# A change to a kernel

A Trainium2 kernel in raw Bass. Each change is traced through the code before it is run; then its result is given, and at the end why.

## The inputs

From the reference program:

~~~python
kernel_name = 'mk_audio_tower_d2_tok_audfeat256_r4_0ecc2e'
~~~

The reference program's inputs, by name, type and shape:

~~~text
x: float32 [8, 4, 750]
L0_tok_conv_w: float32 [9, 4, 4, 3]
L0_tok_conv_b: float32 [9, 4]
L0_tok_bn_gamma: float32 [9, 4]
L0_tok_bn_beta: float32 [9, 4]
L0_tok_bn_mean: float32 [9, 4]
L0_tok_bn_var: float32 [9, 4]
L0_tok_out_w: float32 [64, 4, 1]
L0_tok_out_b: float32 [64]
L0_attn_Q: float32 [8, 32, 64]
L0_attn_K: float32 [8, 32, 64]
L0_attn_VO: float32 [8, 64, 64]
L0_ffn_gate_w: float32 [64, 8]
L0_ffn_gate_b: float32 [8]
L0_ffn_w1: float32 [8, 64, 256]
L0_ffn_b1: float32 [8, 256]
L0_ffn_w2: float32 [8, 256, 64]
L0_ffn_b2: float32 [8, 64]
L1_attn_pos_phases: float32 [4096, 32]
L1_attn_window_deltas: float32 [5]
L1_attn_mc_w: float32 [64, 64]
L1_attn_mc_b: float32 [64]
L1_attn_hop_w1: float32 [96, 64]
L1_attn_hop_b1: float32 [64]
L1_attn_hop_w2: float32 [64, 132]
L1_attn_hop_b2: float32 [132]
L1_attn_cpe_w: float32 [64, 32]
L1_attn_cpe_b: float32 [32]
L1_attn_ve_w: float32 [64, 64]
L1_attn_ve_b: float32 [64]
L1_attn_kce_w: float32 [64, 64]
L1_attn_kce_b: float32 [64]
L1_attn_ksk_w1: float32 [128, 64]
L1_attn_ksk_b1: float32 [64]
L1_attn_ksk_w2: float32 [64, 32]
L1_attn_ksk_b2: float32 [32]
L1_attn_sg_w1: float32 [64, 32]
L1_attn_sg_b1: float32 [32]
L1_attn_sg_w2: float32 [32, 1]
L1_attn_sg_b2: float32 [1]
L1_attn_ln_g: float32 [64]
L1_attn_ln_b: float32 [64]
L1_attn_out_w: float32 [64, 64]
L1_attn_out_b: float32 [64]
L1_ffn_router_w1: float32 [64, 32]
L1_ffn_router_b1: float32 [32]
L1_ffn_router_w2: float32 [32, 6]
L1_ffn_router_b2: float32 [6]
L1_ffn_expert_w1: float32 [6, 64, 64]
L1_ffn_expert_b1: float32 [6, 64]
L1_ffn_expert_w2: float32 [6, 64, 64]
L1_ffn_expert_b2: float32 [6, 64]
L1_ffn_expert_w3: float32 [6, 64, 64]
L1_ffn_expert_b3: float32 [6, 64]
~~~

## The kernel

This version passes the check below. Parts that the changes do not touch are left out, as marked.

~~~python
from contextlib import ExitStack
import concourse.bass as bass
import numpy as np
from concourse import mybir
F32 = mybir.dt.float32
BF16 = mybir.dt.bfloat16
U32 = mybir.dt.uint32
ALU = mybir.AluOpType
ACT = mybir.ActivationFunctionType
AX = mybir.AxisListType.X
B, CIN, L, D = 8, 4, 750, 64
NP, NJ, R = 4, 6, 125
NT, NG = NP * NJ, NP * NJ * 2
HALF = L // 2
# ... lines 15 to 35 left out
NBIAS = 861
def build(nc, t, out):
    with ExitStack() as ctx:
# ... lines 39 to 41 left out
        psum = ctx.enter_context(nc.psum_tensor("psum", [128, 8, 512], F32))
        bank = [psum[:, i, :] for i in range(8)]
# ... lines 44 to 47 left out
        XT = sb("XT", [128, NP * L])
# ... lines 49 to 56 left out
        bias = sb("bias", [128, NBIAS])
# ... lines 58 to 60 left out
        big = sb("big", [128, 2])
        WCOLS = [("gw", 16), ("hop1", 128), ("hop2", 264), ("wta", 320), ("ksk1", 128), ("ksm", 128), ("sg1", 64), ("ksk2", 64), ("sg2", 2), ("outw", 128),
                 ("rw1", 64), ("rw2", 12), ("b1", 16), ("b2", 4), ("e1b", 3), ("e2b", 6), ("kb", 1), ("sgb1", 1),
                 ("hopb", 1), ("rb1", 1), ("lng", 1), ("lnb", 1)]
        wall = sb("wall", [128, sum(n for _, n in WCOLS)])
        W, at = {}, 0
# ... lines 67 to 75 left out
        ASIZE = 37660
        arena = sb("arena", [128, ASIZE])
        def view(at, shape, dt=F32, parts=128):
            n = int(np.prod(shape))
            w = n if dt != BF16 else (n + 1) // 2
            assert at + w <= ASIZE, (at, shape)
            v = arena[0:parts, at:at + w]
            if dt != F32:
                v = v.bitcast(dt)
            if len(shape) > 1:
                dims = [f"d{i}" for i in range(len(shape))]
                v = v.rearrange(f"p ({' '.join(dims)}) -> p {' '.join(dims)}", **dict(zip(dims[1:], shape[1:])))
            return v, at + w
        Fw, at = view(0, [NB * KT, 160], parts=96)
        Wout1, at = view(at, [NS * B, D], parts=97)
        Wout = Wout1[0:96]
        P4, at = view(at, [256], parts=4)
        W96, at = view(at, [256], parts=96)
        xc1, at = view(at, [SEG], parts=97)
        xc = xc1[0:96]
        xs, at = view(at, [SEG], parts=96)
        xr, at = view(at, [SEG], parts=96)
        bmask, at = view(at, [B], parts=96)
        m24, at = view(at, [NS * B], parts=96)
        R4, at = view(at, [96], parts=4)
        bn, at = view(at, [3, NB], parts=96)
        ppt, at = view(at, [NJ * R], parts=PP)
        phases, at = view(at, [NJ * PP + WN], parts=R)
        ppx, at = view(at, [NJ, PP], parts=R)
        qload, at = view(at, [2, 2, 192])
        voload, at = view(at, [2, 4, D])
        early = [("hop1b", 128), ("kskb", 128), ("kcet", 128), ("kce", 64), ("kb1", 1), ("kceb", 1)]
        wearly, at = view(at, [sum(n for _, n in early)])
# ... lines 109 to 115 left out
        assert at <= ASIZE - 3 * 768
        PPF = sb("PPF", [128, L])
        QH, at = view(0, [B, 2, L])
        KH, at = view(at, [B, 2, L])
        CT, at = view(at, [2, 4, L])
        PR, at = view(at, [4, 2, 2 * THIRD], parts=R)
        NS_, at = view(at, [3, THIRD], BF16)
        MX, at = view(at, [2, 2, 4], parts=R)
        M1, at = view(at, [2, 4], parts=R)
        MR, at = view(at, [2, 4], parts=R)
        NM, at = view(at, [2, 64], BF16, parts=R)
        MT, at = view(at, [2, 126], BF16, parts=12)
        RD, at = view(at, [2, 4], parts=R)
        OT, at = view(at, [8, D], parts=R)
        OC, at = view(at, [2, 8, D + 1], parts=R)
        RC, at = view(at, [2, 8], parts=R)
        OR, at = view(at, [D], parts=R)
        XSQ, at = view(at, [NJ, D], parts=R)
        lnb, at = view(at, [4, NJ], parts=R)
        LG, at = view(at, [NJ, E0], parts=R)
        LD, at = view(at, [NJ, E0], parts=R)
        EQ, at = view(at, [NJ, E0], parts=R)
        OH, at = view(at, [NJ, E0], parts=R)
        SO, at = view(at, [NJ + 1, E0], parts=R)
        PX, at = view(at, [NJ, E0], parts=R)
        r1, at = view(at, [9, NJ], parts=R)
        w1p, at = view(0, [4, F0])
        w2e, at = view(at, [E0, 2, D])
        XB, at = view(at, [4, 8, 128])
        XBT, at = view(at, [4, 2 * CH])
        HM, at = view(at, [2, 2, 2, 2 * CH])
        YT, at = view(at, [4, 2 * CH])
        msk = SQ[:, 0, :]
        mski = msk.bitcast(U32)
        assert at <= ASIZE - 3 * 768
        HG, at = view(0, [2 * L])
        KG, at = view(at, [2 * L])
        SG, at = view(at, [2 * L])
        CX, at = view(at, [2 * L])
        CV1 = at + NJ * 256
        CV, at = view(at, [3 * NJ, 2, 2, D], parts=R)
        TC1 = at + 2 * NJ * 128
        CS0 = at
        TC, at = view(at, [6 * NJ, PH, PP], parts=R)
        TK1 = at + NJ * 128
        TK, at = view(at, [3 * NJ, 2, 2, PP], parts=R)
        SC1 = at + 2 * NJ * 128
        SC, at = view(at, [6 * NJ, PH, PP], parts=R)
        SK1 = at + NJ * 128
        SK, at = view(at, [3 * NJ, 2, 2, PP], parts=R)
        both = 6 * NJ * PH * PP + 3 * NJ * 4 * PP
        CS = arena[0:R, CS0:CS0 + 2 * both].rearrange("r (i n p) -> r i n p", i=2, p=PP)
        KS = arena[0:R, CS0 + 6 * NJ * PH * PP:CS0 + 6 * NJ * PH * PP + 2 * both]\
# ... lines 169 to 171 left out
        QF, at = view(at, [8, 2 * R])
        PT, at = view(at, [4, 4, PH, PP], parts=R)
        UV, at = view(at, [2, 4, PP], parts=R)
        UT, at = view(at, [4, 4, PP], parts=R)
        SM, at = view(at, [4, 2, 2, R], parts=R)
        ST, at = view(at, [2, NJ, 2, D])
        WS, at = view(at, [NG * PH], parts=R)
        WA, at = view(at, [4, NG * PH], parts=R)
        WE, at = view(at, [2 * NJ * PH, WN], parts=R)
        WX, at = view(at, [2 * NJ * PH, WN], parts=R)
        GA, at = view(at, [6, NG], parts=R)
        hdl, at = view(at, [WN], parts=R)
        WG, at = view(at, [NJ, 10], parts=R)
        pos1, at = view(at, [L])
        assert at <= ASIZE - 3 * 768, at
# ... lines 187 to 193 stand in the diff
        SEL, at = view(at, [3, 2, D])
        ramp, at = view(at, [3, 2])
        b3r, at = view(at, [D])
        GP, at = view(at, [2, NJ, 2, D], parts=R)
        RH, at = view(at, [2, L])
        GL, at = view(at, [2 * NJ, E1], parts=R)
        GE, at = view(at, [2 * NJ, E1], parts=R)
        GO, at = view(at, [2 * NJ, E1], parts=R)
        GC, at = view(at, [2 * NJ, E1], parts=R)
        GW, at = view(at, [2 * NJ, E1], parts=R)
# ... lines 204 to 209 stand in the diff
                S[n] = ctx.enter_context(nc.semaphore(n))
        sem(*[f"bank_full{i}" for i in range(8)], *[f"bank_free{i}" for i in range(8)])
        sem(*[f"{what}{k}" for k in range(4) for what in ("centred", "squared", "variance", "normed")])
        sem("dve_chain", "act_chain", "pool_chain", "rstd0")
        sem("zeroed", "dma_conv", "dma_weights", "consts", "w96", "conv_w", "bn_var", "bn_rstd",
            "conv_x", "vo_ready", "xbuf_zero",
            "ppt", "ppf", "trig_r", "trig_done")
# ... lines 217 to 223 stand in the diff
            "route1", "route1_ex", "route1_pad", "select", "shift_rows", "out_bias", "out_scaled", "stored")
        gathered = [S["gathered0"], S["gathered1"], S["gathered2"], S["gathered3"]]
        full = [S[f"bank_full{i}"] for i in range(8)]
        free = [S[f"bank_free{i}"] for i in range(8)]
        jobs = {}
        def take(pe, name):
            k = len(jobs)
            jobs[name] = k
            if k >= 8:
                pe.wait_ge(free[k % 8], k // 8)
            return bank[k % 8], full[k % 8]
        def filled(eng, name):
            k = jobs[name]
            eng.wait_ge(full[k % 8], k // 8 + 1)
            return bank[k % 8], free[k % 8]
        def emptied(eng, name):
            k = jobs[name]
            eng.wait_ge(free[k % 8], k // 8 + 1)
# ... lines 242 to 265 left out
        steps1 = [(p, th, ep) for p in range(NP) for th in range(2) for ep in range(3)]
# ... lines 267 to 270 left out
        todo = [("step", k) for k in range(len(steps1) + 3)]
# ... lines 272 to 275 left out
        for x in range(NT + 16):
# ... lines 277 to 302 left out
            for _ in range(PER if x >= FIRST else 0):
                k = todo[0][1]
                if x > gate_at[steps1[min(k, len(steps1) - 1)][0]] + 3:
# ... lines 306 to 358 left out
        def side_jobs(x):
# ... lines 360 to 363 left out
            if b > 0:
# ... lines 365 to 368 left out
                if s == 23:
                    found.append(("slots", b - 1))
# ... lines 371 to 375 left out
        before = [("proj", 0, 0, qk, th, a) for th in range(2) for qk in range(2) for a in range(2)]
# ... lines 377 to 379 left out
        after = [("out", b, j, h) for j in range(4, NJ) for h in range(2)]
# ... lines 381 to 451 left out
        def _(pe):
# ... lines 453 to 529 left out
            def ring(job):
# ... lines 531 to 584 left out
                elif kind == "pos":
                    b = job[1]
                    pe.wait_ge(S["onehot"], b + 1)
# ... lines 588 to 680 left out
            pe.wait_ge(S["w_late"], 16 * 3)
            def expert_in(e):
                emptied(pe, ("xbt", e, 0))
                emptied(pe, ("xbt", e, 1))
                for fh in range(2):
                    for nn in range(2):
                        for a in range(2):
                            r = slice(64 * a, 64 * a + 64)
                            ps, done = take(pe, ("h1", e, a, fh, nn))
# ... lines 690 to 692 left out
            def expert_out(e):
                for a in range(2):
                    for fh in range(2):
                        for nn in range(2):
                            emptied(pe, ("h1", e, a, fh, nn))
                for nn in range(2):
                    ps, done = take(pe, ("y", e, nn))
# ... lines 700 to 705 left out
            def expert_back(e):
                emptied(pe, ("y", e, 0))
                emptied(pe, ("y", e, 1))
                for h in range(2):
                    ps, done = take(pe, ("yb", e, h))
# ... lines 711 to 722 left out
            def hidden(p):
                for h in range(2):
                    emptied(pe, ("xt", 1, p, h))
                for th in range(2):
                    cols = slice(p * L + th * HALF, p * L + (th + 1) * HALF)
                    own = slice(p % 2 * L + th * HALF, p % 2 * L + (th + 1) * HALF)
                    for name, w in (("hop", W["hop1"]), ("sg", W["sg1"])):
                        ps, done = take(pe, (name, p, th))
                        pe.matmul(ps[0:w.shape[1], 0:HALF], w, XT[:, cols], start=True, stop=True).then_inc(done, 1)
                    if th == 0:
                        pe.wait_ge(S["cx"], p + 1)
                    ps, done = take(pe, ("ksk", p, th))
                    pe.matmul(ps[:, 0:HALF], W["ksk1"], XT[:, cols], start=True, stop=False)
                    pe.matmul(ps[:, 0:HALF], W["ksm"], CX[:, own], start=False, stop=True).then_inc(done, 1)
            def tokens(p, h):
                if h == 0:
                    for th in range(2):
                        emptied(pe, ("ksk", p, th))
                    pe.wait_ge(S["hop_act"], 2 * (p + 1))
                for i in range(NJ * p + 3 * h, NJ * p + 3 * h + 3):
                    cols = slice(i * R, (i + 1) * R)
                    own = slice((i - p // 2 * 2 * NJ) * R, (i - p // 2 * 2 * NJ + 1) * R)
                    ps, done = take(pe, ("tok", i))
                    pe.matmul(ps[0:R, 0:320], XT[:, cols], W["wta"], start=True, stop=True)
                    pe.matmul(ps[0:R, 320:384], KG[:, own], W["ksk2"], start=True, stop=True).then_inc(done, 1)
                    ps, done = take(pe, ("ao", i))
# ... lines 749 to 751 left out
            def gate_sums(p):
                pe.wait_ge(S["gate"], p + 1)
                for name, m in (("gcum", triu), ("gtot", ones)):
                    ps, done = take(pe, (name, p))
                    pe.matmul(ps[0:R, 0:2 * NJ], m[0:R, 0:R], GA[:, 0, 2 * NJ * p:2 * NJ * (p + 1)],
                              start=True, stop=True).then_inc(done, 1)
            def features(x):
# ... lines 759 to 762 left out
                for a in range(2):
                    ps, done = take(pe, ("qf", x, a))
                    pe.transpose(ps[:, 0:R], QQ[:, g + a, :], ident[0:R, 0:R])
                    pe.transpose(ps[:, R:2 * R], FF[:, g + a, :], ident[0:R, 0:R]).then_inc(done, 1)
            def masked(x):
                p, j = divmod(x, NJ)
                g = 2 * NJ * (p % 3) + 2 * j
                for k in range(2):
                    ps, done = take(pe, ("sm", x, k))
                    for a in range(2):
                        if k == 0:
                            emptied(pe, ("qf", x, a))
# ... lines 775 to 777 left out
                if j < NJ - 1:
                    ps, done = take(pe, ("state", x))
# ... lines 780 to 784 left out
            def retrieved(x):
                p, j = divmod(x, NJ)
                g = 2 * NJ * (p % 3) + 2 * j
                emptied(pe, ("sm", x, 0))
                emptied(pe, ("sm", x, 1))
                if j:
                    pe.wait_ge(S["state"], p * (NJ - 1) + j)
                ps, done = take(pe, ("ret", x))
# ... lines 793 to 800 left out
            def product(p):
                pe.wait_ge(S["out_scaled"], 1)
                for h in range(2):
                    emptied(pe, ("xt", 2, p, h))
                for h in range(2):
                    ps, done = take(pe, ("product", p, h))
                    for n in range(3):
                        c = p * L + (3 * h + n) * R
# ... lines 809 to 811 left out
            def router(p):
                if p == 0:
                    pe.wait_ge(S["w_late"], 16 * 11)
                for th in range(2):
                    emptied(pe, ("xt", 3, p, th))
                for th in range(2):
                    cols = slice(p * L + th * HALF, p * L + (th + 1) * HALF)
                    ps, done = take(pe, ("rh", p, th))
                    pe.matmul(ps[0:64, 0:HALF], W["rw1"], XT[:, cols], start=True, stop=True).then_inc(done, 1)
            def logit(p):
                for th in range(2):
                    emptied(pe, ("rh", p, th))
                ps, done = take(pe, ("lg", p))
# ... lines 825 to 828 left out
            def gates(p):
# ... lines 830 to 832 left out
                for th in range(2):
                    ps, done = take(pe, ("gt", p, th))
                    for n in range(3):
                        j = 3 * th + n
                        last = pe.transpose(ps[:, n * R:(n + 1) * R],
# ... lines 838 to 843 stand in the diff
                for a in range(2):
                    r = slice(64 * a, 64 * a + 64)
                    ps, done = take(pe, ("l1", k, a))
                    pe.matmul(ps[:, 0:HALF], e1w[r, ep, :], XT[r, cols], start=True, stop=True,
                              tile_position=(64 * a, 0)).then_inc(done, 1)
            def gate_spread(k):
                p, th, ep = steps1[k]
                emptied(pe, ("gt", p, th))
                for e in range(2):
                    r = slice(64 * e, 64 * e + 64)
                    ps, done = take(pe, ("gate", k, e))
                    pe.matmul(ps[:, 0:HALF], SEL[r, ep].rearrange("r a d -> r (a d)"),
                              GT[r, p % 2, th * HALF:(th + 1) * HALF], start=True, stop=True,
                              tile_position=(64 * e, 0)).then_inc(done, 1)
            def layer2(k):
                ep = steps1[k][2]
                for a in range(2):
                    emptied(pe, ("l1", k, a))
                out2 = [take(pe, ("l2", k, e)) for e in range(2)]
                for c in range(2):
                    for e in range(2):
                        r = slice(64 * e, 64 * e + 64)
                        ps, done = out2[e]
                        last = pe.matmul(ps[64 * c:64 * c + 64, 0:HALF], e2w[r, ep, :],
                                         H1[(2 * k + (c + e) % 2) % 4][r], start=True, stop=True,
                                         tile_position=(64 * e, 64 * c))
                        if c:
# ... lines 871 to 879 stand in the diff
                    pe.matmul(out3[e][0][r, 0:HALF], b3r[r], GT[r, p % 2, th * HALF:(th + 1) * HALF],
                              start=True, stop=False, tile_position=(64 * e, 64 * e))
                for ep in range(3):
                    for c in range(2):
                        for e in range(2):
                            r, o = slice(64 * e, 64 * e + 64), (c + e) % 2
                            ps, done = out3[e]
                            last = pe.matmul(ps[64 * o:64 * o + 64, 0:HALF], e3w[r, ep, c, :],
                                             H2[6 * (n % 2) + 2 * ep + c][r], start=(ep == 0 and c == 1),
                                             stop=(ep == 2), tile_position=(64 * e, 64 * o))
                            if ep == 2 and c:
                                last.then_inc(done, 1)
            def turned(n):
                emptied(pe, ("l3", n, 1))
                ps, done = take(pe, ("yt", n))
# ... lines 895 to 898 left out
            ps, done = take(pe, "out_bias")
            pe.matmul(ps[0:R, 0:128], QF[:, 0, 0:R], W["outw"], start=True, stop=True).then_inc(done, 1)
            for event in events:
# ... lines 902 to 915 left out
                elif kind == "retrieved":
                    retrieved(x)
                elif kind == "product":
                    product(event[2])
                elif kind == "router":
# ... lines 921 to 926 stand in the diff
                    if x < len(steps1):
                        layer1(x)
                    if 1 <= x <= len(steps1):
                        gate_spread(x - 1)
                        layer2(x - 1)
# ... lines 932 to 936 left out
        def _(sp):
# ... lines 938 to 969 left out
            sp.dma_start(w1p[0:64], t["L0_ffn_w1"][0:4].rearrange("e d f -> d e f")).then_inc(S["w_late"], 16)
            sp.dma_start(w1p[64:128], t["L0_ffn_w1"][4:8].rearrange("e d f -> d e f")).then_inc(S["w_late"], 16)
            sp.dma_start(w2e.rearrange("f e h d -> f (e h) d"),
                         t["L0_ffn_w2"].rearrange("e (h f) d -> f (e h) d", h=2)).then_inc(S["w_late"], 16)
            sp.wait_ge(S["scattered"], 16 * NG)
# ... lines 975 to 978 left out
            for e in range(4):
                emptied(sp, ("yb", e, 0))
                emptied(sp, ("yb", e, 1))
                sp.dma_start(ybuf[2 * e * ROWS:2 * (e + 1) * ROWS].rearrange("(r c) d -> r (c d)", r=128),
                             XB[:, e].rearrange("r c x -> r (c x)")).then_inc(S["y_stored"], 16)
            sp.wait_ge(S["late_zero"], 1)
            for a in range(2):
                r = slice(64 * a, 64 * a + 64)
                w2 = t["L1_ffn_expert_w2"].rearrange("(ep e) d h -> e d ep h", e=2)
                sp.dma_start(e1w[r].rearrange("d ep (e h) -> d (ep e) h", e=2),
                             t["L1_ffn_expert_w1"].rearrange("e d h -> d e h")).then_inc(S["w_late"], 16)
                sp.dma_start(e2w[r], w2[a]).then_inc(S["w_late"], 16)
                sp.dma_start(e3w[r].rearrange("d ep e h -> d (ep e) h"),
                             t["L1_ffn_expert_w3"].rearrange("e d h -> d e h")).then_inc(S["w_late"], 16)
                sp.dma_start(b3r[70 * a:70 * a + E1], t["L1_ffn_expert_b3"]).then_inc(S["w_late"], 16)
            for n in range(2 * NP):
                p, th = divmod(n, 2)
                emptied(sp, ("yt", n))
# ... lines 997 to 1001 left out
        def _(pool):
            n_ = [0]
            def link(ins):
                n_[0] += 1
                ins.then_inc(S["pool_chain"], 1)
                pool.wait_ge(S["pool_chain"], n_[0])
# ... lines 1008 to 1064 left out
            for job in order:
# ... lines 1066 to 1107 left out
                elif kind == "choose":
                    b = job[1]
                    pool.wait_ge(S["onehot"], b + 1)
# ... lines 1111 to 1119 left out
                elif kind == "slots":
# ... lines 1121 to 1133 left out
                elif kind == "scatter":
# ... lines 1135 to 1137 left out
                    pool.indirect_dma_start(out=xbuf, out_offset=bass.IndirectOffsetOnAxis(ap=slot_in[:, g:g + 1],
                                                                                           axis=0),
                                            in_=XN[:, p, j, a, :], in_offset=None, bounds_check=E0 * ROWS - 1,
                                            oob_is_err=False).then_inc(S["scattered"], 16)
            pool.memset(big[:, 0:1], 1.0e4).then_inc(S["big"], 1)
            pool.memset(big[:, 1:2], -1.0e4).then_inc(S["big"], 1)
# ... lines 1144 to 1151 left out
            pool.iota(out=pos1, pattern=[[1, L]], base=1, channel_multiplier=0,
# ... lines 1153 to 1161 left out
            for event in events:
# ... lines 1163 to 1170 left out
                elif kind == "room":
                    k = jobs[("ao", NT - 1)]
                    pool.wait_ge(full[k % 8], k // 8 + 1)
                    pool.memset(b3r, 0.0).then_inc(S["late_zero"], 1)
                    link(pool.memset(GP, 0.0))
                    for n in range(4):
                        link(pool.iota(out=ramp[32 * n:32 * n + 32], pattern=[[2, 3], [6 - 12 * (n // 2), 2]],
                                       base=7 * (n // 2), channel_multiplier=-1,
                                       allow_small_or_imprecise_dtypes=True))
# ... lines 1180 to 1185 stand in the diff
                ps, done = filled(act, ("conv", i))
                if i == 0:
                    act.wait_ge(S["w96"], 1)
                act.activation(xr, ps[0:96, 0:SEG], ACT.Relu, bias=W96[:, PAR + i:PAR + i + 1]).then_inc(done, 1)
                if i == 4:
                    for qk in range(2):
                        for a in range(2):
                            ps, done = filled(act, ("qkp", qk, a))
                            act.wait_ge(S["zeroed"], 1)
                            act.activation(qkp[:, a, qk, :], ps[:, 0:256], ACT.Copy).then_inc(done, 1)
                if i == 5:
                    ps, done = filled(act, "kcet")
                    act.activation(W["kcet"][0:64, 0:64], ps[0:64, 0:64], ACT.Copy)
                    act.activation(W["kcet"][0:64, 64:128], ps[0:64, 0:64], ACT.Copy).then_inc(done, 1)
                    ps2, done2 = filled(act, "kb")
                    act.activation(W["kb"], ps2[:, 0:1], ACT.Identity, bias=W["kb1"]).then_inc(done2, 1)
                    for h in range(2):
                        ps, done = filled(act, ("ppt", h))
                        act.activation(ppt[:, h * HALF:(h + 1) * HALF], ps[0:PP, 0:HALF], ACT.Copy)\
                           .then_inc(done, 1)
                if i == 6:
                    ps, done = filled(act, "ksm")
                    for a in range(2):
                        r = slice(64 * a, 64 * a + 64)
                        last = act.activation(W["ksm"][r, 64 * a:64 * a + 64], ps[r, 0:64], ACT.Copy)
                    last.then_inc(done, 1)
                    for h in range(2):
                        ps, done = filled(act, ("ppf", h))
                        act.activation(PPF[:, h * HALF:(h + 1) * HALF], ps[:, 0:HALF], ACT.Identity, bias=W["hopb"])\
                           .then_inc(done, 1)
            for n, (half, s) in enumerate(halves):
                if n % 2:
                    ps, done = filled(act, ("h0", half, s))
                    act.activation(H[:, :, 2 * s + half].rearrange("r p a d -> r a p d"),
                                   ps[0:R, :].rearrange("r (a p d) -> r a p d", a=2, p=NP), ACT.Copy).then_inc(done, 1)
# ... lines 1221 to 1228 left out
            def to_xt(k, p):
                for h in range(2):
                    ps, done = filled(act, ("xt", k, p, h))
                    act.activation(XT[:, p * L + h * HALF:p * L + (h + 1) * HALF], ps[:, 0:HALF], ACT.Copy)\
# ... lines 1233 to 1237 left out
            act.activation(trig[:, 0, :], trig[:, 0, :], ACT.Sin, bias=halfpi[0:R, :], scale=-1.0)\
               .then_inc(S["trig_done"], 1)
            to_xt(0, 0)
            def projected(job):
# ... lines 1242 to 1244 left out
                act.activation((QH if qk == 0 else KH)[:, p + NP * a, g, th * HALF:(th + 1) * HALF],
                               ring_bank[k % RB][:, 0:HALF], ACT.Copy,
# ... lines 1247 to 1254 left out
            def ctx_out(m):
# ... lines 1256 to 1259 left out
                act.activation(CT[:, b % 2, hp, th * THIRD:(th + 1) * THIRD], ctx_bank[:, 0:THIRD], ACT.Copy)\
                   .then_inc(S["ctx_out"], 1)
            def copied(job):
# ... lines 1263 to 1267 left out
                act.activation(OC[:, n % 2, 4 * h:4 * h + 4, :], ring_bank[k % RB][0:R, 0:4 * (D + 1)]
                               .rearrange("r (h c) -> r h c", c=D + 1), ACT.Copy).then_inc(ring_free[k % RB], 1)
            def weigh(b):
                act.wait_ge(S["route_ld"], b + 1)
                act.activation(LD, LD, ACT.Exp).then_inc(S["route_ex"], 1)
# ... lines 1273 to 1288 left out
            def copy_out(name, dst):
                ps, done = filled(act, name)
                k = jobs[name]
                act.activation(dst, ps[0:dst.shape[0], 0:dst.shape[1]], ACT.Copy).then_inc(done, 1)
            for e in range(4):
                copy_out(("xbt", e, 0), XBT[:, e, 0:CH])
            for kind, e in ffn_order:
                if kind == "h1":
                    for fh in range(2):
                        for nn in range(2):
                            ps, done = filled(act, ("h1", e, 0, fh, nn))
                            act.activation(HM[:, e % 2, 0, fh, nn * CH:(nn + 1) * CH], ps[:, 0:CH], ACT.Relu,
                                           bias=W["b1"][:, 2 * e + fh:2 * e + fh + 1]).then_inc(done, 1)
                elif kind == "y":
                    for nn in range(2):
                        ps, done = filled(act, ("y", e, nn))
                        act.activation(YT[:, e, nn * CH:(nn + 1) * CH], ps[:, 0:CH], ACT.Identity,
                                       bias=W["b2"][:, e:e + 1]).then_inc(done, 1)
                else:
                    copy_out(("yb", e, 0), XB[0:RW, e, 0:4, :].rearrange("r c d -> r (c d)"))
            def hidden(p):
                for th in range(2):
                    own = slice(p % 2 * L + th * HALF, p % 2 * L + (th + 1) * HALF)
                    emptied(act, ("hop", p, th))
                    act.activation(HG[:, own], HG[:, own], ACT.Gelu).then_inc(S["hop_act"], 1)
                    for name, dst, b_, w in (("sg", SG, W["sgb1"], 64), ("ksk", KG, W["kb"], 128)):
                        ps, done = filled(act, (name, p, th))
                        act.activation(dst[0:w, own], ps[0:w, 0:HALF], ACT.Gelu, bias=b_[0:w, :]).then_inc(done, 1)
            def squash(p):
                for i in range(NJ * p, NJ * p + NJ):
                    emptied(act, ("ao", i))
# ... lines 1320 to 1324 left out
                act.activation(GA[:, 0, g].rearrange("r (n c) -> r n c", c=2), WG[:, :, 8:10], ACT.Sigmoid).then_inc(S["gate"], 1)
# ... lines 1326 to 1332 left out
            def cosines(p):
# ... lines 1334 to 1336 left out
                for i, x in enumerate(phases_of(p, TC, TK)):
                    act.wait_ge(S["absd"], 2 * p + i + 1)
                    act.activation(x, x, ACT.Sin, bias=halfpi[0:R, :], scale=-PI).then_inc(S["cosines"], 1)
            def memory_features(q):
# ... lines 1341 to 1344 left out
                act.wait_ge(S["gate"], p + 1)
                for n in range(4):
                    v = CV[:, tiles.start + n // 2, n % 2, 1, :]
                    act.activation(v, v, ACT.Copy, scale=GA[:, 0, 4 * q + n:4 * q + n + 1])
                act.wait_ge(S["prod"], q + 1)
                for n in range(4):
                    key = 4 * (tiles.start + n // 2) + n % 2
                    act.activation(QQ[:, g.start + n, 64:128].rearrange("r (i p) -> r i p", i=2), KS[:, :, key, :],
                                   ACT.Copy, scale=GA[:, 5, 4 * q + n:4 * q + n + 1])
                for i, x in ((0, TK), (1, SK)):
                    act.activation(FF[:, g, 64 + 32 * i:96 + 32 * i].rearrange("r (j a) p -> r j a p", a=2),
                                   x[:, tiles, 1], ACT.Copy)
                    last = act.activation(FF[:, g, 32 * i:32 * i + 32].rearrange("r (j a) p -> r j a p", a=2),
                                          trig[:, i, 2 * c * PP:(2 * c + 2) * PP]
                                          .rearrange("r (j p) -> r j p", p=PP)
                                          .unsqueeze(2).to_broadcast([R, 2, 2, PP]), ACT.Copy)
                last.then_inc(S["memory"], 1)
            def feature_tiles(x):
                for a in range(2):
                    ps, done = filled(act, ("qf", x, a))
# ... lines 1365 to 1367 left out
                    act.activation(QF[:, (2 * x + a) % 8, :], ps[:, 0:2 * R], ACT.Copy).then_inc(done, 1)
            def retrieved_out(x):
                p, j = divmod(x, NJ)
                ps, done = filled(act, ("ret", x))
                act.wait_ge(S["h_pre"], p + 1)
                act.activation(XN[:, p, j].rearrange("r a d -> r (a d)"), ps[0:R, 0:128], ACT.Copy)\
                   .then_inc(done, 1)
            def router_hidden(p):
                for th in range(2):
                    ps, done = filled(act, ("rh", p, th))
# ... lines 1378 to 1380 left out
                    act.activation(RH[0:64, p % 2, th * HALF:(th + 1) * HALF], ps[0:64, 0:HALF], ACT.Relu,
                                   bias=W["rb1"][0:64, :]).then_inc(done, 1)
# ... lines 1383 to 1390 left out
            def gate_tiles(p):
# ... lines 1392 to 1394 left out
                for th in range(2):
                    ps, done = filled(act, ("gt", p, th))
# ... lines 1397 to 1399 left out
                    act.activation(GT[:, p % 2, th * HALF:(th + 1) * HALF], ps[:, 0:HALF], ACT.Copy).then_inc(done, 1)
            def hidden1(k):
                ep = steps1[k][2]
                for a in range(2):
                    ps, done = filled(act, ("l1", k, a))
                    if k >= 2:
                        n = jobs[("l2", k - 2, a)]
                        act.wait_ge(full[n % 8], n // 8 + 1)
                    act.activation(H1[(2 * k + a) % 4], ps[:, 0:HALF], ACT.Relu, bias=W["e1b"][:, ep:ep + 1])\
                       .then_inc(done, 1)
            def summed(n):
                ps, done = filled(act, ("l3", n, 0))
                if n >= 2:
# ... lines 1413 to 1426 stand in the diff
            act.wait_ge(full[k % 8], k // 8 + 1)
            act.activation(W["outw"], W["outw"], ACT.Copy, scale=W["lng"]).then_inc(S["out_scaled"], 1)
            for event in events:
                kind, x = event[0:2]
                if kind == "centre":
# ... lines 1432 to 1454 left out
                elif kind == "weighed":
                    last_softmax(x)
                elif kind == "gates":
                    gate_tiles(x)
                elif kind == "step":
# ... lines 1460 to 1466 stand in the diff
        def _(dve):
            n_ = [0]
            def link(ins):
                n_[0] += 1
                ins.then_inc(S["dve_chain"], 1)
                dve.wait_ge(S["dve_chain"], n_[0])
            link(dve.memset(Fw, 0.0))
            ps, done96 = filled(dve, "w96")
# ... lines 1475 to 1494 left out
            for i in range(NB):
# ... lines 1496 to 1505 left out
                emptied(dve, ("conv", i))
# ... lines 1507 to 1509 left out
                if i == 6:
                    x0, x1 = phases, trig[:, 0, :]
                    dve.tensor_scalar(x0[:, NJ * PP:], bias[0:R, WD:WD + WN], 0.1, None, ALU.mult)
# ... lines 1513 to 1519 left out
            for n, (half, s) in enumerate(halves):
                if n % 2 == 0:
                    ps, done = filled(dve, ("h0", half, s))
                    dve.tensor_copy(H[:, :, 2 * s + half].rearrange("r p a d -> r a p d"),
                                    ps[0:R, :].rearrange("r (a p d) -> r a p d", a=2, p=NP)).then_inc(done, 1)
            for half, s in halves:
                emptied(dve, ("h0", half, s))
# ... lines 1527 to 1556 left out
            for job in before:
                if job[0] == "proj" and job[3] == 1:
# ... lines 1559 to 1561 left out
                    dve.tensor_copy(KH[:, p + NP * a, g, th * HALF:(th + 1) * HALF], ring_bank[k % RB][:, 0:HALF])\
                       .then_inc(ring_free[k % RB], 1)
            for job in order:
# ... lines 1565 to 1589 left out
                elif job[0] == "xt":
# ... lines 1591 to 1593 left out
                    dve.tensor_copy(XT[r, p * L + h * HALF:p * L + (h + 1) * HALF], ps[r, 0:HALF])\
                       .then_inc(done, 1)
                elif job[0] == "logits":
                    dve.tensor_tensor(LG, ps[0:R, 0:NJ * E0].rearrange("r (g e) -> r g e", e=E0),
                                      rows(bias[0:R, GB:GB + E0], NJ), ALU.add).then_inc(done, 1)
                    ring_emptied(dve, job)
                elif job[0] == "choose":
                    link(dve.reduce_max(mx, LG, AX))
                    dve.tensor_tensor(LD, LG, over(mx, NJ, E0), ALU.subtract).then_inc(S["route_ld"], 1)
# ... lines 1603 to 1605 left out
                    dve.tensor_tensor(OH, rows(iota8, NJ), over(im, NJ, E0), ALU.is_equal).then_inc(S["onehot"], 1)
                elif job[0] == "pos":
# ... lines 1608 to 1610 left out
                    dve.wait_ge(S["route_ex"], b + 1)
# ... lines 1612 to 1659 left out
            dve.wait_ge(S["big"], 2)
# ... lines 1661 to 1673 left out
            def residual(p):
# ... lines 1675 to 1677 left out
                dve.tensor_tensor(v, v, rows(bias[0:R, OBX:OBX + 128], NJ), ALU.add).then_inc(S["h_pre"], 1)
            def running_mean(p):
# ... lines 1680 to 1682 left out
                link(dve.tensor_tensor_scan(CX[:, own], ones[:, 0:1].to_broadcast([128, L]), XT[:, cols], 0.0,
                                            ALU.mult, ALU.add))
                dve.tensor_tensor(CX[:, own], CX[:, own], pos1, ALU.mult).then_inc(S["cx"], 1)
            def hop_hidden(p):
                for th in range(2):
                    ps, done = filled(dve, ("hop", p, th))
                    own = slice(p % 2 * L + th * HALF, p % 2 * L + (th + 1) * HALF)
                    dve.tensor_tensor(HG[:, own], ps[:, 0:HALF], PPF[:, th * HALF:(th + 1) * HALF], ALU.add)\
                       .then_inc(done, 1)
            def tokens_out(p, h):
                for i in range(NJ * p + 3 * h, NJ * p + 3 * h + 3):
                    n = NJ * (p % 3) + i - NJ * p
                    ps, done = filled(dve, ("tok", i))
                    dve.tensor_tensor(CV[:, n].rearrange("r a c d -> r (a c d)"), ps[0:R, 0:256],
                                      bias[0:R, CVB:CVB + 256], ALU.add)
                    dve.tensor_tensor(TK[:, n].rearrange("r k a p -> r (k a p)"), ps[0:R, 256:384],
                                      bias[0:R, KSB:KSB + 128], ALU.add).then_inc(done, 1)
                    ps, done = filled(dve, ("ao", i))
                    dve.tensor_tensor(TC[:, 2 * n:2 * n + 2].rearrange("r g h p -> r (g h p)"), ps[0:R, 0:256],
                                      bias[0:R, TCB:TCB + 256], ALU.add)
                    if p and i == NJ * p:
                        dve.wait_ge(S["gate"], p)
                    dve.tensor_tensor(WG[:, i - NJ * p], ps[0:R, 256:266], bias[0:R, WGB:WGB + 10], ALU.add)\
                       .then_inc(done, 1)
            def widths(p):
                if p == 0:
                    link(dve.tensor_tensor(hdl, bias[0:R, WD:WD + WN], bias[0:R, WD:WD + WN], ALU.mult))
# ... lines 1710 to 1717 left out
            def weights(p):
# ... lines 1719 to 1730 left out
                ps, done = filled(dve, ("gcum", p))
                ps2, done2 = filled(dve, ("gtot", p))
                g = slice(2 * NJ * p, 2 * NJ * (p + 1))
                dve.tensor_copy(GA[:, 2, g], ps2[0:R, 0:2 * NJ]).then_inc(done2, 1)
                emptied(dve, ("gtot", p))
# ... lines 1736 to 1741 left out
                emptied(dve, ("gcum", p))
# ... lines 1743 to 1772 left out
            def masked(x):
                p, j = divmod(x, NJ)
                for k2 in range(2):
                    ps, done = filled(dve, ("sm", x, k2))
# ... lines 1777 to 1781 left out
                if j < NJ - 1:
                    ps, done = filled(dve, ("state", x))
# ... lines 1784 to 1793 left out
            def choices(p):
                ps, done = filled(dve, ("lg", p))
                link(dve.tensor_tensor(GL, ps[0:R, 0:ng * E1].rearrange("r (g e) -> r g e", e=E1),
                                       rows(bias[0:R, RB2:RB2 + E1], ng), ALU.add))
# ... lines 1798 to 1831 left out
                                GW.rearrange("r (j a) e -> r j (a e)", a=2).unsqueeze(2)
                                .to_broadcast([R, NJ, 2, 2 * E1]))\
                   .then_inc(S["route1_pad"], 1)
            def gated(k):
                n, ep = divmod(k, 3)
# ... lines 1837 to 1850 stand in the diff
                dve.tensor_tensor(YS[:, n % 2, :], YS[:, n % 2, :], ps[:, 0:HALF], ALU.add).then_inc(done, 1)
            def added(n):
                p, th = divmod(n, 2)
                ps, done = filled(dve, ("yt", n))
                v = H[:, p, 3 * th:3 * th + 3].rearrange("r j a d -> r (j a d)")
                dve.tensor_tensor(v, v, ps[0:R, 0:3 * 128], ALU.add).then_inc(done, 1)
            ps, done = filled(dve, "out_bias")
            link(dve.tensor_tensor(bias[0:R, OBX:OBX + 128].rearrange("r (a d) -> r a d", a=2),
                                   ps[0:R, 0:128].rearrange("r (a d) -> r a d", a=2),
                                   rows(bias[0:R, OB:OB + D], 2), ALU.add))
            dve.sem_inc(S["out_bias"], 1)
            dve.sem_inc(done, 1)
            for event in events:
# ... lines 1864 to 1884 left out
                elif kind == "product":
                    p = event[2]
                    for h in range(2):
                        ps, done = filled(dve, ("product", p, h))
# ... lines 1889 to 1891 left out
                elif kind == "centre":
                    p = event[2]
                    for i in range(NJ if x == 2 else 0):
                        emptied(dve, ("ret", NJ * p + i))
                    for h in range(2 if x == 3 else 0):
                        emptied(dve, ("product", p, h))
                    centre(x, p, pairs(XN if x == 2 else H, p), pairs(XN, p))
                elif kind == "variance":
# ... lines 1900 to 1905 stand in the diff
                    if 1 <= x <= len(steps1):
                        gated(x - 1)
                    if x >= 4 and x % 3 == 1:
                        summed(x // 3 - 1)
                    if x >= 5 and x % 3 == 2:
# ... lines 1911 to 1921 left out
def kernel(**inputs):
# ... lines 1923 to 1930 left out
    out = nc.dram_tensor("out_0", (B, L, D), F32, kind="ExternalOutput").ap()
# ... lines 1932 to 1934 left out
~~~

## The check

Each version is built for the chip and then run in the instruction-level simulator with its race detector on. The run must end, and the outputs must be finite and agree with the reference within bounds. A version can fail by a data race, a semaphore race, a deadlock, NaN or inf, wrong values, a read of memory that it has not written, or a refusal by the build. The simulator fills memory that was never written with NaN and refuses most reads of bytes that still belong to an earlier tile.

## Change 1, to the kernel above

~~~diff
--- before.py
+++ after.py
@@ -187,7 +187,7 @@
         H2 = [arena[:, at_ + n * HALF:at_ + n * HALF + HALF] for at_ in (CV1, TC1, SC1) for n in range(4)]
         H1 = [arena[:, at_ + n * HALF:at_ + n * HALF + HALF] for at_ in (TK1, SK1) for n in range(2)]
         GT, _ = view(CV1 + NJ * 256, [2, L])
-        H2R = [arena[:, TC1 + 2 * NJ * 128 + n * HALF:TC1 + 2 * NJ * 128 + n * HALF + HALF] for n in range(4)]
+        GS = [arena[:, TC1 + 2 * NJ * 128 + n * HALF:TC1 + 2 * NJ * 128 + n * HALF + HALF] for n in range(4)]
         e1w, at = view(0, [3, 128])
         e2w, at = view(at, [3, D])
         e3w, at = view(at, [3, 2, D])
@@ -204,6 +204,8 @@
         g1, at = view(at, [8, 2 * NJ], parts=R)
         YS, at = view(at, [2, HALF])
         assert at <= 4 * 2 * L, at
+        BB, at_b = view(at - 2 * HALF, [6 * 129], parts=64)
+        assert at_b <= 4 * 2 * L, at_b
         S = {}
         def sem(*names):
             for n in names:
@@ -217,7 +219,7 @@
         sem("ring_full", "ring_free0", "ring_free1", "ring_free2", "ring_free3", "v_ready", "mx_ready", "shift_in", "shift_dma0", "shift_dma1",
             "st_done", "exp_done", "pv_done", "ctx_out",
             "att_h", "rc_ready", "lnb_sum", "lnb_x", "lnb_ssq", "lnb_done", "onehot_sum", "pos_ready", "memory", "big_set", "dma_prep")
-        sem("late_zero", "w_late", "big", "route_ld", "route_ex", "onehot", "slots", "scattered", "xb_loaded0", "xb_loaded1", "xb_loaded2", "xb_loaded3",
+        sem("late_zero", "b2_laid", "w_late", "big", "route_ld", "route_ex", "onehot", "slots", "scattered", "xb_loaded0", "xb_loaded1", "xb_loaded2", "xb_loaded3",
             "y_stored", "gathered0", "gathered1", "gathered2", "gathered3",
             "pos", "cx", "hop_act", "tanh", "width", "gate", "warg", "wexp", "wab", "gc", "rg", "sines", "absd",
             "cosines", "prod", "qf_ready", "state", "h_pre", "lnx",
@@ -838,6 +840,13 @@
                                             GP[:, p % 2, j].rearrange("r s c -> r (s c)"),
                                             ident[0:R, 0:R])
                     last.then_inc(done, 1)
+            def bias3():
+                pe.wait_ge(S["b2_laid"], 1)
+                ps, done = take(pe, ("b3",))
+                for n in range(6):
+                    last = pe.matmul(ps[:, 0:D], BB[:, 128 * n:128 * n + 128], e3w[0:64, n // 2, n % 2, :],
+                                     start=(n == 0), stop=(n == 5))
+                last.then_inc(done, 1)
             def layer1(k):
                 p, th, ep = steps1[k]
                 cols = slice(p * L + th * HALF, p * L + (th + 1) * HALF)
@@ -871,9 +880,11 @@
                             last.then_inc(done, 1)
             def layer3(n):
                 p, th = divmod(n, 2)
+                if not n:
+                    emptied(pe, ("b3",))
                 for ep in range(3):
                     for e in range(2):
-                        emptied(pe, ("gate", 3 * n + ep, e))
+                        emptied(pe, ("l2", 3 * n + ep, e))
                 out3 = [take(pe, ("l3", n, e)) for e in range(2)]
                 for e in range(2):
                     r = slice(64 * e, 64 * e + 64)
@@ -921,6 +932,8 @@
                     router(x)
                 elif kind == "logit":
                     logit(x)
+                    if not x:
+                        bias3()
                 elif kind == "gates":
                     gates(x)
                 elif kind == "step":
@@ -1180,6 +1193,13 @@
                     pool.tensor_scalar(SEL.rearrange("r p a d -> r (p a) d"),
                                        over(ramp.rearrange("r p a -> r (p a)"), 6, D), 0.0, None,
                                        ALU.is_equal).then_inc(S["select"], 1)
+                    link(pool.memset(BB, 0.0))
+                    spots = BB.rearrange("h (ep e c) -> h e ep c", ep=3, e=2)
+                    bias2 = W["e2b"][0:64, :].rearrange("h (ep e) -> h e ep", e=2)
+                    for e in range(2):
+                        pool.tensor_copy(spots[:, e, :, 0], bias2[:, e])
+                        link(pool.tensor_copy(spots[:, e, :, 70], bias2[:, e]))
+                    pool.tensor_scalar(W["e2b"], W["e2b"], -1.0, None, ALU.mult).then_inc(S["b2_laid"], 1)
         @block.scalar
         def _(act):
             for i in range(NB):
@@ -1413,14 +1433,12 @@
                     k = jobs[("yt", n - 2)]
                     act.wait_ge(full[k % 8], k // 8 + 1)
                 act.activation(YS[:, n % 2, :], ps[:, 0:HALF], ACT.Copy).then_inc(done, 1)
-            def hidden2(k):
-                ep = steps1[k][2]
+            def gates_out(k):
                 for a in range(2):
-                    ps, done = filled(act, ("l2", k, a))
+                    ps, done = filled(act, ("gate", k, a))
                     if k >= 2:
-                        emptied(act, ("gate", k - 2, a))
-                    act.activation(H2R[(2 * k + a) % 4], ps[:, 0:HALF], ACT.Relu, bias=W["e2b"][:, 2 * ep + a:2 * ep + a + 1])\
-                       .then_inc(done, 1)
+                        emptied(act, ("l2", k - 2, a))
+                    act.activation(GS[(2 * k + a) % 4], ps[:, 0:HALF], ACT.Copy).then_inc(done, 1)
             act.wait_ge(S["dma_weights"], 16 * len(wd))
             act.activation(QF[:, 0, 0:R], ones[:, 0:R], ACT.Copy, scale=W["lnb"]).then_inc(S["shift_rows"], 1)
             k = jobs["out_bias"]
@@ -1460,7 +1478,7 @@
                     if x < len(steps1):
                         hidden1(x)
                     if 1 <= x <= len(steps1):
-                        hidden2(x - 1)
+                        gates_out(x - 1)
                     if x >= 4 and x % 3 == 1:
                         summed(x // 3 - 1)
         @block.vector
@@ -1837,14 +1855,17 @@
                 if k == 0:
                     i = jobs[("ret", 2 * NJ - 1)]
                     dve.wait_ge(full[i % 8], i // 8 + 1)
+                if k == 0:
+                    dve.wait_ge(S["b2_laid"], 1)
                 for a in range(2):
-                    emptied(dve, ("l2", k, a))
-                    g, done = filled(dve, ("gate", k, a))
+                    emptied(dve, ("gate", k, a))
+                    h, done = filled(dve, ("l2", k, a))
                     if n >= 2:
                         i = jobs[("l3", n - 2, 1)]
                         dve.wait_ge(full[i % 8], i // 8 + 1)
-                    dve.tensor_tensor(H2[6 * (n % 2) + 2 * ep + a], H2R[(2 * k + a) % 4], g[:, 0:HALF], ALU.mult)\
-                       .then_inc(done, 1)
+                    floor = W["e2b"][:, 2 * ep + a:2 * ep + a + 1]
+                    dve.scalar_tensor_tensor(H2[6 * (n % 2) + 2 * ep + a], h[:, 0:HALF], floor, GS[(2 * k + a) % 4],
+                                             ALU.max, ALU.mult).then_inc(done, 1)
             def summed(n):
                 emptied(dve, ("l3", n, 0))
                 ps, done = filled(dve, ("l3", n, 1))
@@ -1900,6 +1921,10 @@
                     variance(x, event[2])
                 elif kind == "logit":
                     choices(x)
+                    if not x:
+                        ps, done = filled(dve, ("b3",))
+                        dve.wait_ge(S["w_late"], 16 * 11)
+                        dve.tensor_tensor(b3r, b3r, ps[:, 0:D], ALU.add).then_inc(done, 1)
                 elif kind == "weighed":
                     route(x)
                 elif kind == "step":
~~~

### Trace

1. Hunks in order.
- `H2R` becomes `GS`, at the same four arena addresses.
- `BB` is added: 6*129 words, 64 partitions, starting at `at - 2 * HALF`, which is the start of `YS`.
- Semaphore `b2_laid` is added.
- PE `bias3` is added: job `("b3",)`, six matmuls over `BB` and `e3w`.
- `layer3` waits on `b3` and on `l2` in place of `gate`.
- `bias3()` is called at `logit` 0.
- Pool `room` builds `BB`, then negates `W["e2b"]`.
- ACT `hidden2` becomes `gates_out`, copying the gate banks to `GS`.
- DVE `gated` reads `l2` from PSUM with `scalar_tensor_tensor`.
- DVE adds the `b3` bank into `b3r` at `logit` 0.

2. Algebra. The old value is relu(x+b)·g. The new one is max(x,−b)·g, and the identity relu(x+b) = max(x,−b)+b leaves b·g missing. After layer 3 that missing part is g·(b2[E]@W3[E]) for each expert E. The `b3r` matmul against `GT` already forms g·b3[E], so adding b2[E]@W3[E] to row E restores the result exactly.

3. Which rows of `b3r`? The load is `b3r[70 * a:70 * a + E1]`: rows 0..5 and 70..75 for the six experts. In `spots`, c is 129, so expert n=2ep+e writes columns 129n and 129n+70. Window n is `BB[:, 128 * n:128 * n + 128]`.
- n=0: columns 0 and 70.
- n=3: 387−384=3 and 73.
- n=5: 645−640=5 and 75, with the window ending at 768 of 774.

Each window holds only its own two columns. The result lands on rows n and 70+n, with zeros elsewhere.

4. Right weights? `e3w[0:64, n // 2, n % 2, :]` is expert 2·(n//2)+n%2 = n, since the load is `d ep e h -> d (ep e) h`. `layer3` uses `e3w[r, ep, c, :]` with `H2[... 2*ep + c]`, and `H2[...+a]` comes from `l2` bank a. In `layer2`, bank e contracts `e2w[r, ep, :]` for expert half e. The bias column `2 * ep + a` matches both before and after, and so does the Pool's `h (ep e) -> h e ep`.

5. `BB` space. From 0: e1w 384, e2w 192, e3w 384 (960); SEL 384 (1344); ramp 6; b3r 64 (1414); GP 1536 (2950); RH 1500 (4450); five 72-word tiles (4810); g1 96 (4906); YS 750 (5656). BB covers 4906..5680, below 6000. It overlaps no live tile of this phase except `YS`.

6. Who used those bytes before? They lie inside `CX` (4500..6000). The last printed `CX` reader is the `ksk` matmul of p=3. Pool waits for full of `("ao", NT - 1)`, issued later on PE; the Trainium skill's TensorE page says matmuls complete in program order. The DVE writes of `CX` precede that matmul through `cx`. So the memset follows them all.

7. Does ACT's `YS` write in `summed(0)` hit `BB` while PE reads it? ACT waits `filled(act, ("l3", n, 0))`. PE reaches that after `emptied(pe, ("b3",))`, which follows DVE's wait on full `b3`, set by the last of the six matmuls. Ordered, and the Pool writes sit before that through `b2_laid`.

8. Pool sequence. `link(memset BB)`; per e, one unlinked copy to column 0, then a linked copy to column 70; then the negation with `b2_laid`. The Trainium skill's GPSIMD page warns that consecutive Pool instructions are no barrier between cores. Here each core works on its own partitions throughout (start partition 0). The linked second copy completes only when all cores have finished it, hence after the first copy. All BB writes are therefore finished before the increment, and the in-place `e2b` write follows its readers.

9. Is `W["e2b"]` loaded when Pool reads it? ACT waits `dma_weights` at `16 * len(wd)`, then writes `QF[:, 0, 0:R]` and increments `shift_rows`. PE's `out_bias` matmul reads that QF before the event loop; its wait sits in left-out lines 895 to 898. Pool follows PE's last `ao`. The printed lines show no missing edge.

10. `e3w` for `bias3`: `router(0)` waits `w_late` 16*11; three loads plus 2·4 make 11. DVE waits the same count before touching `b3r`, whose memset precedes its DMA through `late_zero`. `layer3(0)` reads `b3r` after `emptied(pe, ("b3",))`, the increment of DVE's add. Closed.

11. Job accounting. `b3`: one take, one `done` increment by DVE. `gate`: one increment by ACT per (k,a). `l2`: one by DVE per (k,a). No second releaser of either appears in the printed code. Later jobs shift by one bank, but all use `jobs[...]`.

12. Can the swap deadlock? Away from l3/yt, one step takes l1,l1,g,g,l2,l2.
- A g take waits on the previous step's l1 (ACT), where no other job is taken between the steps.
- An l2 take then waits on the previous step's g (ACT, `gates_out`).
- An l1 take then waits on l2 two steps earlier (DVE).

At x=1: ACT does hidden1(1), then gates_out(0); DVE gated(0) needs gate 0 emptied and l2 0 full. A middle trip, k=7: ACT waits l2 of k=5 emptied, done by gated(5). Last, k=23: l2 of 21. All point backwards. `bias3` waits on `b2_laid`, from the same Pool `room` event that already feeds `router(0)` through `late_zero`. No cycle.

13. `GS` reuse. `GS[(2k+a)%4]` repeats after two steps, and `emptied(act, ("l2", k - 2, a))` is the increment on the DVE instruction that read it. DVE's read follows `emptied(dve, ("gate", k, a))`, ACT's copy. `layer3`'s wait on l2 covers the H2 writes, since l2's increment now sits on that instruction.

14. First `GS` write: the slot formerly held TC of p=2, and ACT now gets there after gate(0) full rather than l2(0) full. PE issues these within one step, and ACT has already passed hidden1(1). The TC readers and event schedule are left out. No printed line shows an edge lost.

15. Legality. `scalar_tensor_tensor` takes one PSUM tensor, one SBUF tensor and a [128,1] SBUF scalar, all starting at partition 0: the PSUM page allows one PSUM tensor input. Pool operands are all SBUF. `b3` is one accumulation group in its own bank, start only at n=0, 64 columns. DVE sees negated `e2b` after `b2_laid` at k=0.

16. Weighing: no fault found. The riskiest new access is `BB` lying over `YS` and `CX`, closed by the `ao` wait before it and `emptied(pe, ("b3",))` after it; the residue is the slightly earlier first `GS` write over left-out readers. The forecast is that the version should pass.

Verdict before the run: it passes the check (chance of passing: 83 in 100).

### Result

The version passed the check. It also gave the right result on a Trainium2 chip.

## Why change 1 passed

A near version failed with a data race:

~~~text
PsumBankConflict: PSUM bank conflict (core 0): DVE READ(psum) and the earlier PE WRITE(psum) both use PSUM bank 2, partitions 0-31, and nothing orders them: the earlier instruction is PE instruction #5359 and engine DVE is only synchronized with PE instructions through #5345.
Prior Instruction I-8357 :  PE Matmult out=[dt.float32@psum_set+1088:[[4096, 125], [1, 64]]] in=[dt.float32@arena_set+32720:[[37660, 128], [1, 64]], dt.float32@arena_set+26182:[[37660, 128], [1, 125]]] start_tensor_calc=False stop_tensor_calc=True tile_size=(128, 128) tile_position=(0, 0)  update:S[bank_full2]++1
[cut]
~~~

From that version to this one:

~~~diff
--- before.py
+++ after.py
@@ -1925,5 +1925,5 @@
                         ps, done = filled(dve, ("b3",))
                         dve.wait_ge(S["w_late"], 16 * 11)
-                    dve.tensor_tensor(b3r, b3r, ps[:, 0:D], ALU.add).then_inc(done, 1)
+                        dve.tensor_tensor(b3r, b3r, ps[:, 0:D], ALU.add).then_inc(done, 1)
                 elif kind == "weighed":
                     route(x)
~~~

The place most easily broken is the DVE fold of the `b3` bank into `b3r`. PE takes that bank once, since `bias3()` is called under `if not x:`. DVE must therefore wait, read and release it once too. In the passing version `filled(dve, ("b3",))`, the `w_late` wait and the add ending in `.then_inc(done, 1)` all stand under the same `if not x:`.

In the near version the add alone stood one level out. By the code it then ran at every `logit` event, with no new `filled` call. After the first it would read whatever `ps` last named, add that to `b3r` again and increment a stale `done`.

The message shows the first consequence: a DVE read of bank 2, with DVE synchronized only through PE #5345, against PE write #5359. The printed part of the message does not name the reading instruction; it is likely this add. The writer, a 125 by 64 output ending in `bank_full2`, is likely a `retrieved` matmul, whose lines are left out. The rule comes from the code's bank protocol and the message, and agrees with the PSUM page: two engines on one bank and quadrant need a semaphore between them. The printed message reports neither the extra increments nor the repeated sums.

The trace in hindsight. The forecast was right. Step 11 decided it with "one take, one `done` increment by DVE"; that count is what the near version breaks. Step 10 supplies the order of load, add and `layer3(0)`. Step 16 ranked `BB` over `YS` and `CX` as riskiest and did not single out the guard around the add. Steps 9 and 14 rested on left-out lines, the wait before `out_bias` and the older TC readers. The pass settles both for the simulator; on the chip only a correct result was seen.

To carry over. When a one-time PSUM job is added inside a repeated event, check that the take, the wait, the read and the release all sit under the same condition, because a read outside it reuses a stale bank handle that nothing orders.
